# A change to a kernel

A Trainium2 kernel in Tile for eight cores. Each change is traced through the code before it is run; then its result is given, and at the end why.

## The inputs

From the reference program:

~~~python
kernel_name = 'mk_prb_d1_jaxref_r8_cccf64'
~~~

The reference program's inputs, by name, type and shape, before any split over the cores:

~~~text
L0_attn_h: bfloat16 [4, 512, 256]
L0_attn_w_q_a: bfloat16 [256, 192]
L0_attn_g_q_a: bfloat16 [192]
L0_attn_w_q_b: bfloat16 [192, 3072]
L0_attn_w_kv_a: bfloat16 [256, 128]
L0_attn_g_kv_a: bfloat16 [64]
L0_attn_w_kv_b: bfloat16 [64, 4096]
L0_attn_w_o: bfloat16 [2048, 256]
L0_ffn_router_w: bfloat16 [64, 256]
L0_ffn_w_gate: bfloat16 [64, 256, 96]
L0_ffn_w_up: bfloat16 [64, 256, 96]
L0_ffn_w_down: bfloat16 [64, 96, 256]
~~~

## The kernel

This version passes the check below.

~~~python
import numpy as np
import ml_dtypes
from concourse import mybir
import concourse.bass as bass
BF = mybir.dt.bfloat16
F32 = mybir.dt.float32
ALU = mybir.AluOpType
AF = mybir.ActivationFunctionType
AX = mybir.AxisListType
G8 = [list(range(8))]
ALL = ("core_a", "core_b", "hbm")
SCALE = 1.0 / float(np.sqrt(192.0))
def input_shard_spec():
    return {
        "L0_attn_h": (("core_a", "core_b"), None, None),
        "L0_attn_w_q_b": (None, ALL),
        "L0_attn_w_kv_b": (None, ALL),
        "L0_attn_w_o": (ALL, None),
        "L0_ffn_w_gate": (ALL, None, None),
        "L0_ffn_w_up": (ALL, None, None),
        "L0_ffn_w_down": (ALL, None, None),
    }
def _tables():
    bf = ml_dtypes.bfloat16
    p = np.arange(128)
    ident = np.eye(128)
    ones = np.ones((128, 128))
    strict = (p[:, None] < p[None, :]).astype(np.float64)
    iota1 = np.broadcast_to((np.arange(64) + 1)[None, :, None], (128, 64, 2)).reshape(128, 128)
    scan = np.broadcast_to((np.arange(8) > 0)[None, None, :], (128, 8, 8)).reshape(128, 64)
    e2 = np.concatenate([np.eye(64), np.eye(64)], 0)
    dsel = np.zeros((128, 4, 8))
    for c in range(4):
        dsel[0::2, c, 2 * c] = 1
        dsel[1::2, c, 2 * c + 1] = 1
    inv = 1.0 / 10000.0 ** (np.arange(0, 64, 2) / 64.0)
    def cs(pos):
        f = pos[..., None] * inv
        c = np.concatenate([np.cos(f), np.cos(f)], -1)
        s = np.concatenate([-np.sin(f), np.sin(f)], -1)
        return c, s
    kc, ks = cs((np.arange(4)[None, :] * 128 + p[:, None]).astype(np.float64))
    stat = np.concatenate(
        [ident, strict, iota1, scan, e2, dsel.reshape(128, 32), kc[..., 0:32].reshape(128, 128), ks.reshape(128, 256)], 1
    )
    dyn = []
    for h in range(2):
        pos = (np.arange(2)[:, None] * 256 + 2 * p[None, :] + h).reshape(256).astype(np.float64)
        c, s = cs(pos)
        r = np.arange(64)
        neg = np.where(p[None, :] > 2 * r[:, None] + h, -1e30, 0.0)
        dyn.append(np.concatenate([np.concatenate([c.T, c.T], 0), np.concatenate([s.T, s.T], 0), np.concatenate([neg, neg], 0)], 1))
    return stat.astype(bf), np.stack(dyn, 1).astype(bf)
ORDER = "a" + "mm" + "a" + "mm" + "ama" + "am" + "am" + "am" + "am" + "am" + "amm" + "am" + "am" + "mm" + "amamma" + "aaaa" + "1aaaam0"
def kernel(tc, ins, outs):
    nc = tc.nc
    from contextlib import ExitStack
    ET = mybir.EngineType
    with ExitStack() as es:
        es.enter_context(tc.manual_schedule(engines={ET.PE, ET.Activation, ET.DVE}))
        _Kernel(tc, ins, outs, es).run()
class _Kernel:
    def __init__(self, tc, ins, outs, es):
        self.tc, self.nc, self.ins, self.out, self.es = tc, tc.nc, ins, outs[0], es
        stat_np, dyn_np = _tables()
        self.stat_d = self.nc.inline_tensor(stat_np, name="cst_stat")
        self.dyn_d = self.nc.inline_tensor(dyn_np, name="cst_dyn")
        self.nstat = stat_np.shape[1]
        self.pool = es.enter_context(tc.sbuf_pool(name="sb", bufs=1))
        self.dpool = es.enter_context(tc.sbuf_pool(name="dp", bufs=1))
        self.t1p = es.enter_context(tc.sbuf_pool(name="t1p", bufs=2))
        self.ppool = es.enter_context(tc.sbuf_pool(name="pt", bufs=6))
        self.wk = es.enter_context(tc.psum_pool(name="wk", bufs=2))
        self.sp = es.enter_context(tc.psum_pool(name="sp", bufs=3))
        self.op = es.enter_context(tc.psum_pool(name="op", bufs=1))
    def W(self, dt=F32):
        return self.wk.tile([128, 512 if dt == F32 else 1024], dt, name="w", tag="w")
    def S(self, dt=F32):
        return self.sp.tile([128, 512 if dt == F32 else 1024], dt, name="s", tag="s")
    def O(self, i, dt=F32):
        return self.op.tile([128, 512 if dt == F32 else 1024], dt, name=f"o{i}", tag=f"o{i}")
    def T(self, shape, dt=BF, name=None):
        return self.pool.tile(shape, dt, name=name)
    def gather(self, dst, src, stream):
        with self.tc.collective(replica_groups=G8, shared_outs=[dst], sems=1, stream=stream) as cc:
            (s0,) = cc.sems
            n = cc.remote_dma_broadcast_einops(dst, src, remote_sem=s0, repeat="R p f -> S p R f")
            cc.wait_inc(s0, n, acquire=[dst])
    def a2a(self, dst, src, stream):
        with self.tc.collective(replica_groups=G8, shared_outs=[dst], sems=1, stream=stream) as cc:
            (s0,) = cc.sems
            n = cc.remote_dma_broadcast_einops(dst, src, remote_sem=s0, rearrange="R p S f -> S p R f")
            cc.wait_inc(s0, n, acquire=[dst])
    def run(self):
        self.fin = self.T([128, 2, 256], BF, "fin")
        self.every = self.T([128, 2, 8, 256], BF, "every")
        self.ax = self.T([128, 2, 256], F32, "ax")
        self.front()
        a = self.attention()
        m = self.moe()
        for who in ORDER:
            if who in "01":
                self.final(int(who))
            else:
                next({"a": a, "m": m}[who], None)
    def warm(self, n):
        for _ in range(n):
            self.nc.tensor.matmul(self.dm[:], self.ones[:], self.warmr[:], start=True, stop=True)
    def front(self):
        nc, T, ins = self.nc, self.T, self.ins
        x = ins["L0_attn_h"]
        wqb = ins["L0_attn_w_q_b"]
        pev = wqb[:, :].rearrange("r (i d) -> r i d", i=2)
        cst = T([128, self.nstat], BF, "cst")
        xb = T([128, 4, 256], BF, "xb")
        self.xo = xo = T([128, 2, 256], BF, "xo")
        wq0 = T([128, 384], BF, "wq0")
        wq1 = T([64, 384], BF, "wq1")
        wkv = T([64, 512], BF, "wkv")
        wo = T([128, 2, 256], BF, "wo")
        pay = T([128, 384], BF, "pay")
        rt = T([64, 256], BF, "rt")
        wqa = T([128, 2, 192], BF, "wqa")
        wkva = T([128, 2, 128], BF, "wkva")
        gq = T([128, 192], BF, "gq")
        gk = T([128, 64], BF, "gk")
        dyn = T([128, 640], BF, "dyn")
        self.wg = wg = T([128, 4, 4, 96], BF, "wg")
        self.wu = wu = T([128, 4, 4, 96], BF, "wu")
        self.wd = wd = T([96, 8, 256], BF, "wd")
        hs = nc.scalar.partition_id() % 2
        nc.sync.dma_start(out=cst[:, 0:128], in_=self.stat_d[:, 0:128])
        nc.scalar.dma_start(
            out=xo[:].unsqueeze(2),
            in_=x[0, :, :].rearrange("(j p h) f -> p j h f", j=2, h=2)[:, :, bass.ds(hs, 1), :],
        )
        nc.sync.dma_start(out=rt[:], in_=ins["L0_ffn_router_w"][:, :])
        nc.sync.dma_start(out=wq0[:], in_=wqb[0:128, :])
        nc.sync.dma_start(out=wq1[:], in_=wqb[128:192, :])
        nc.sync.dma_start(out=wkv[:], in_=ins["L0_attn_w_kv_b"][:, :])
        nc.sync.dma_start(out=xb[:], in_=x[0, :, :].rearrange("(t p) f -> p t f", p=128))
        nc.sync.dma_start(out=wqa[:], in_=ins["L0_attn_w_q_a"][:, :].rearrange("(c p) o -> p c o", c=2))
        nc.sync.dma_start(out=pay[:, 128:256].rearrange("p (i d) -> p i d", i=2), in_=pev[0:128, :, 128:192])
        nc.sync.dma_start(out=pay[64:128, 256:384].rearrange("p (i d) -> p i d", i=2), in_=pev[128:192, :, 128:192])
        nc.sync.dma_start(out=wkva[:], in_=ins["L0_attn_w_kv_a"][:, :].rearrange("(c p) o -> p c o", c=2))
        nc.sync.dma_start(out=cst[:, 128:], in_=self.stat_d[:, 128:])
        nc.sync.dma_start(out=gq[:], in_=ins["L0_attn_g_q_a"][:].unsqueeze(0).to_broadcast([128, 192]))
        nc.sync.dma_start(out=gk[:], in_=ins["L0_attn_g_kv_a"][:].unsqueeze(0).to_broadcast([128, 64]))
        nc.sync.dma_start(out=wo[:], in_=ins["L0_attn_w_o"][:, :].rearrange("(i p) o -> p i o", i=2))
        o = 0
        def cut(n):
            nonlocal o
            o += n
            return cst[:, o - n : o]
        ident, strict, iota1, scan, e2, dsel, kcos, ksin = (cut(n) for n in (128, 128, 128, 64, 64, 32, 128, 256))
        self.ident, self.strict, self.iota1, self.scan, self.e2, self.dsel = ident, strict, iota1, scan, e2, dsel
        self.qcos, self.qsin, self.neg = dyn[:, 0:256], dyn[:, 256:512], dyn[:, 512:640]
        self.warmr = T([128, 512], BF, "warmr")
        self.ones = ones = T([128, 128], BF, "ones")
        nc.vector.memset(ones[:], 1.0)
        nc.vector.memset(self.warmr[:], 1.0)
        nh = T([128, 8], F32, "nh")
        nc.gpsimd.memset(nh[:], -0.5)
        self.kk = kk = T([128, 4, 130], BF, "kk")
        nc.gpsimd.memset(kk[:, :, 128:129], 1.0)
        self.hm = T([96, 2, 4, 64, 2], BF, "hm")
        self.zs = T([128, 8, 8], BF, "zs")
        self.part = T([128, 2, 8, 256], BF, "part")
        nc.gpsimd.memset(self.zs[:], 0.0)
        nc.gpsimd.memset(self.hm[:], 0.0)
        for j in range(2):
            nc.gpsimd.memset(self.part[:, j, 4:8, :], 0.0)
        self.dm = self.O(2)
        self.warm(8)
        st = T([128, 6, 6], F32, "st")
        mv = T([128, 6, 2], F32, "mv")
        nm = T([128, 6], F32, "nm")
        ve = T([128, 6], F32, "ve")
        rs = T([128, 6], F32, "rs")
        nmr = T([128, 2], F32, "nmr")
        xc = T([128, 6, 256], BF, "xc")
        ve6 = T([128, 6], F32, "ve6")
        rr = T([128, 6], F32, "rr")
        m6 = T([128, 6], F32, "m6")
        ms = T([128, 8], F32, "ms")
        sq = T([128, 192], BF, "sq")
        pr = self.O(0, BF)
        for c in range(2):
            nc.tensor.transpose(pr[:, c * 64 : c * 64 + 64], rt[:, c * 128 : c * 128 + 128], ident[0:64, 0:64])
        wrT = T([128, 2, 64], BF, "wrT")
        nc.scalar.copy(wrT[:], pr[:, 0:128].rearrange("p (c n) -> p c n", c=2))
        pto = self.S(BF)
        for j in range(2):
            for c in range(2):
                nc.tensor.transpose(pto[:, c * 256 + j * 128 : c * 256 + j * 128 + 128], xo[:, j, c * 128 : c * 128 + 128], ident)
        xoT = T([128, 2, 256], BF, "xoT")
        nc.scalar.copy(xoT[:], pto[:, 0:512].rearrange("p (c n) -> p c n", c=2))
        for j in range(2):
            nc.vector.bn_stats(st[:, j, :], xo[:, j, :])
        for j in range(2):
            nc.vector.bn_aggr(mv[:, j, :], st[:, j, :])
        nc.vector.tensor_scalar_add(ve[:, 0:2], mv[:, 0:2, 1], 1e-5)
        nc.gpsimd.tensor_tensor(rs[:, 0:2], ve[:, 0:2], nh[:, 0:2], op=ALU.pow)
        nc.vector.tensor_scalar_mul(nm[:, 0:2], mv[:, 0:2, 0], -1.0)
        for j in range(2):
            nc.vector.tensor_scalar(xc[:, j, :], xo[:, j, :], mv[:, j, 0:1], None, op0=ALU.subtract)
        nc.vector.tensor_scalar_mul(ve6[:, 0:2], ve[:, 0:2], 1e-6)
        plg = self.O(1)
        for c in range(2):
            nc.tensor.matmul(plg[:, 256:320], ones[:], wrT[:, c, :], start=(c == 0), stop=(c == 1))
        pt = self.W(BF)
        for i in range(2):
            nc.tensor.transpose(pt[:, i * 192 : i * 192 + 128], wq0[:, i * 192 : i * 192 + 128], ident)
            nc.tensor.transpose(pt[:, i * 192 + 128 : i * 192 + 192], wq1[:, i * 192 : i * 192 + 128], ident[0:64, 0:64])
        self.warm(2)
        wsb = T([128, 64], F32, "wsb")
        nc.vector.tensor_copy(wsb[:], plg[:, 256:320])
        for j in range(2):
            for c in range(2):
                nc.tensor.matmul(plg[:, j * 64 : j * 64 + 64], xoT[:, c, j * 128 : j * 128 + 128], wrT[:, c, :], start=(c == 0), stop=(c == 1))
        ptc = self.S(BF)
        for j in range(2):
            for c in range(2):
                nc.tensor.transpose(ptc[:, c * 256 + j * 128 : c * 256 + j * 128 + 128], xc[:, j, c * 128 : c * 128 + 128], ident)
        for i in range(2):
            nc.tensor.transpose(pt[:, 384 + i * 64 : 448 + i * 64], wkv[:, i * 256 : i * 256 + 128], ident[0:64, 0:64])
            nc.tensor.transpose(pt[:, 512 + i * 64 : 576 + i * 64], wkv[:, i * 256 + 128 : i * 256 + 256], ident[0:64, 0:64])
        wT = T([128, 640], BF, "wT")
        self.xns = xns = T([128, 2, 4, 64], BF, "xns")
        lg = T([128, 2, 64], F32, "lg")
        mx = T([128, 2, 8], F32, "mx")
        Ms = T([128, 8, 2, 8], BF, "Ms")
        nb = T([128, 2], F32, "nb")
        ex = T([128, 2, 64], F32, "ex")
        em = T([128, 2, 64], F32, "em")
        Z = T([128, 2], F32, "Z")
        s8 = T([128, 2], F32, "s8")
        den = T([128, 2], F32, "den")
        rden = T([128, 2], F32, "rden")
        Ws = T([128, 8, 2, 8], BF, "Ws")
        qn = T([128, 2, 256], BF, "qn")
        nc.scalar.copy(wT[:], pt[:, 0:640])
        for j in range(2):
            nc.vector.scalar_tensor_tensor(lg[:, j, :], wsb[:], nm[:, j : j + 1], plg[:, j * 64 : j * 64 + 64], op0=ALU.mult, op1=ALU.add)
        nc.vector.tensor_tensor(nmr[:], nm[:, 0:2], rs[:, 0:2], op=ALU.mult)
        for j in range(2):
            nc.scalar.activation(xns[:, j], xo[:, j, :].rearrange("p (q c) -> p c q", c=4), AF.Identity, bias=nmr[:, j : j + 1], scale=rs[:, j : j + 1])
        for j in range(2):
            nc.vector.max(mx[:, j, :], lg[:, j, :])
        for j in range(2):
            nc.vector.tensor_scalar(Ms[:, :, j, :], lg[:, j, :].rearrange("p (s e) -> p s e", s=8), mx[:, j, 7:8], None, op0=ALU.is_ge)
        self.Mr = Mr = T([128, 8, 16], BF, "Mr")
        self.a2a(Mr[:], Ms[:].rearrange("p s j e -> p s (j e)"), "c")
        self.xall = xall = T([128, 8, 512], BF, "xall")
        self.gather(xall[:], xns[:].rearrange("p j c q -> p (j c q)"), "a")
        xcoT = T([128, 2, 256], BF, "xcoT")
        nc.vector.tensor_copy(xcoT[:], ptc[:, 0:512].rearrange("p (c n) -> p c n", c=2))
        nc.vector.scalar_tensor_tensor(nb[:], mx[:, :, 0], -1.0, rs[:, 0:2], op0=ALU.mult, op1=ALU.mult)
        for j in range(2):
            nc.scalar.activation(ex[:, j, :], lg[:, j, :], AF.Exp, bias=nb[:, j : j + 1], scale=rs[:, j : j + 1], accum_out=Z[:, j : j + 1])
        self.warm(4)
        pm = self.W()
        for i in range(2):
            wuk = wT[:, 384 + i * 64 : 448 + i * 64]
            nc.tensor.matmul(pm[:, i * 64 : i * 64 + 64], wT[:, i * 192 : i * 192 + 128], wuk, start=True, stop=True)
            nc.tensor.matmul(pm[0:64, 128 + i * 64 : 192 + i * 64], wT[:, i * 192 + 128 : i * 192 + 192], wuk, start=True, stop=True)
        nc.vector.tensor_copy(pay[:, 0:128], pm[:, 0:128])
        nc.vector.tensor_copy(pay[0:64, 256:384], pm[0:64, 128:256])
        self.wall = wall = T([128, 8, 384], BF, "wall")
        self.wvo = wvo = T([128, 8, 256], BF, "wvo")
        self.gather(wall[:], pay[:], "b")
        for hf in range(2):
            pa = slice(64 * hf, 64 * hf + 64)
            es_ = slice(4 * hf, 4 * hf + 4)
            for w_, nme in ((wg, "L0_ffn_w_gate"), (wu, "L0_ffn_w_up")):
                nc.gpsimd.tensor_copy(w_[64 * hf : 64 * hf + 1, 0, 0, 0:1], pay[64 * hf : 64 * hf + 1, 0:1])
                nc.sync.dma_start(out=w_[pa].rearrange("p e c f -> p e (c f)"), in_=ins[nme][es_, :, :].rearrange("e (p c) f -> p e (c f)", c=4))
        nc.gpsimd.tensor_copy(wd[0:1, 0, 0:1], pay[0:1, 256:257])
        nc.sync.dma_start(out=wd[:], in_=ins["L0_ffn_w_down"][:, :, :].rearrange("e f o -> f e o"))
        nc.scalar.dma_start(out=dyn[:].unsqueeze(1), in_=self.dyn_d[:, bass.ds(hs, 1), :])
        pq = self.S()
        for j in range(2):
            for c in range(2):
                nc.tensor.matmul(pq[:, j * 192 : j * 192 + 192], xcoT[:, c, j * 128 : j * 128 + 128], wqa[:, c, :], start=(c == 0), stop=(c == 1))
        for j in range(2):
            nc.scalar.activation(sq[:], pq[:, j * 192 : j * 192 + 192], AF.Square, accum_out=ms[:, j : j + 1])
        pm2 = self.O(0)
        for i in range(2):
            nc.tensor.matmul(pm2[i * 64 : i * 64 + 64, 0:256], wT[:, 512 + i * 64 : 576 + i * 64], wo[:, i, :], start=True, stop=True)
        self.warm(7)
        for t in range(2, 6):
            nc.vector.bn_stats(st[:, t, :], xb[:, t - 2, :])
        for t in range(2, 6):
            nc.vector.bn_aggr(mv[:, t, :], st[:, t, :])
        nc.vector.tensor_scalar_mul(nm[:, 2:6], mv[:, 2:6, 0], -1.0)
        nc.vector.tensor_scalar_add(ve[:, 2:6], mv[:, 2:6, 1], 1e-5)
        nc.gpsimd.tensor_tensor(rs[:, 2:6], ve[:, 2:6], nh[:, 2:6], op=ALU.pow)
        self.slots_a()
        self.slots_b()
        self.warm(2)
        nc.vector.scalar_tensor_tensor(m6[:, 0:2], ms[:, 0:2], 1.0 / 192, ve6[:, 0:2], op0=ALU.mult, op1=ALU.add)
        nc.gpsimd.tensor_tensor(rr[:, 0:2], m6[:, 0:2], nh[:, 0:2], op=ALU.pow)
        nc.vector.tensor_scalar_mul(ve6[:, 2:6], ve[:, 2:6], 1e-6)
        self.slots_c()
        self.build_D(0, 3)
        for j in range(2):
            nc.vector.scalar_tensor_tensor(qn[:, j, 0:192], pq[:, j * 192 : j * 192 + 192], rr[:, j : j + 1], gq[:], op0=ALU.mult, op1=ALU.mult)
        nc.vector.tensor_copy(qn[:, :, 192:256], qn[:, :, 128:192])
        self.build_D(3, 5)
        for j in range(2):
            nc.vector.scalar_tensor_tensor(
                em[:, j, :].rearrange("p (s e) -> p s e", s=8),
                ex[:, j, :].rearrange("p (s e) -> p s e", s=8),
                1.0,
                Ms[:, :, j, :],
                op0=ALU.mult,
                op1=ALU.mult,
                accum_out=s8[:, j : j + 1],
            )
        nc.vector.scalar_tensor_tensor(den[:], Z[:], 1e-20, s8[:], op0=ALU.mult, op1=ALU.add)
        nc.vector.reciprocal(rden[:], den[:])
        for j in range(2):
            nc.vector.tensor_scalar(Ws[:, :, j, :], em[:, j, :].rearrange("p (s e) -> p s e", s=8), rden[:, j : j + 1], None, op0=ALU.mult)
        self.build_D(5, 8)
        self.Wr = Wr = T([128, 8, 16], BF, "Wr")
        self.a2a(Wr[:], Ws[:].rearrange("p s j e -> p s (j e)"), "c")
        ptb = self.W(BF)
        xcT = T([128, 2, 512], BF, "xcT")
        for t in range(2, 6):
            nc.scalar.activation(xc[:, t, :], xb[:, t - 2, :], AF.Identity, bias=nm[:, t : t + 1])
        for t in range(4):
            for c in range(2):
                nc.tensor.transpose(ptb[:, c * 512 + t * 128 : c * 512 + t * 128 + 128], xc[:, 2 + t, c * 128 : c * 128 + 128], ident)
        self.qT = qT = T([128, 2, 256], BF, "qT")
        for c in range(2):
            nc.scalar.copy(xcT[:, c], ptb[:, c * 512 : c * 512 + 512])
        pkv = self.O(1)
        for t in range(4):
            for c in range(2):
                nc.tensor.matmul(pkv[:, t * 128 : t * 128 + 128], xcT[:, c, t * 128 : t * 128 + 128], wkva[:, c, :], start=(c == 0), stop=(c == 1))
        pqt = self.S(BF)
        for j in range(2):
            for c in range(2):
                nc.tensor.transpose(pqt[:, c * 256 + j * 128 : c * 256 + j * 128 + 128], qn[:, j, c * 128 : c * 128 + 128], ident)
        self.warm(5)
        pkv3 = pkv[:].rearrange("p (t d) -> p t d", t=4)
        for t in range(4):
            nc.scalar.activation(sq[:, 0:64], pkv3[:, t, 0:64], AF.Square, accum_out=ms[:, 2 + t : 3 + t])
        kp = T([128, 4, 64], F32, "kp")
        k1 = T([128, 4, 64], F32, "k1")
        k2 = T([128, 4, 64], F32, "k2")
        nc.scalar.copy(qT[:], pqt[:, 0:512].rearrange("p (c n) -> p c n", c=2))
        for t in range(4):
            nc.scalar.activation(kp[:, t, :], pkv3[:, t, 64:128], AF.Copy, scale=rs[:, 2 + t : 3 + t])
        pvo = T([128, 256], BF, "pvo")
        nc.scalar.copy(pvo[:], pm2[:, 0:256])
        self.gather(wvo[:], pvo[:], "b")
        nc.vector.scalar_tensor_tensor(m6[:, 2:6], ms[:, 2:6], 1.0 / 64, ve6[:, 2:6], op0=ALU.mult, op1=ALU.add)
        nc.gpsimd.tensor_tensor(rr[:, 2:6], m6[:, 2:6], nh[:, 2:6], op=ALU.pow)
        self.psw = psw = T([128, 8, 2, 2, 64], BF, "psw")
        for s, src, cp in ((0, wall[:, :, 128:256], nc.vector.tensor_copy), (1, wall[:, :, 256:384], nc.vector.tensor_copy)):
            lo = 64 * s
            v = src[lo:128].rearrange("p r (i t f) -> p r i t f", i=2, t=2)
            dst = psw[lo:128, :, s].rearrange("p r i (t f) -> p r i t f", t=2)
            for t in range(2):
                cp(dst[:, :, :, t, :], v[:, :, :, 1 - t, :])
        kc3 = kcos.rearrange("p (t d) -> p t d", t=4).unsqueeze(2).to_broadcast([128, 4, 2, 32])
        ks3 = ksin.rearrange("p (t d) -> p t d", t=4)
        nc.vector.tensor_tensor(k1[:].rearrange("p t (a d) -> p t a d", a=2), kp[:].rearrange("p t (a d) -> p t a d", a=2), kc3, op=ALU.mult)
        nc.vector.tensor_tensor(k2[:, :, 0:32], kp[:, :, 32:64], ks3[:, :, 0:32], op=ALU.mult)
        nc.vector.tensor_tensor(k2[:, :, 32:64], kp[:, :, 0:32], ks3[:, :, 32:64], op=ALU.mult)
        for t in range(4):
            nc.vector.scalar_tensor_tensor(kk[:, t, 64:128], pkv3[:, t, 0:64], rr[:, 2 + t : 3 + t], gk[:], op0=ALU.mult, op1=ALU.mult)
        nc.vector.tensor_tensor(kk[:, :, 0:64], k1[:], k2[:], op=ALU.add)
        self.kT = T([128, 2, 512], BF, "kT")
    def keys_T(self):
        nc, kk, kT = self.nc, self.kk, self.kT
        pkt = self.O(2, BF)
        for a in (1, 0):
            for t in range(4):
                for hf in range(2):
                    nc.tensor.transpose(pkt[64 * hf : 64 * hf + 64, a * 512 + t * 128 : a * 512 + t * 128 + 128], kk[:, t, a * 64 : a * 64 + 64], self.ident)
        nc.scalar.copy(kT[:, 0], pkt[:, 0:512])
        nc.vector.tensor_copy(kT[:, 1], pkt[:, 512:1024])
    def slots_a(self):
        nc, T, Mr = self.nc, self.T, self.Mr
        M5 = Mr[:].rearrange("p (b h) (j e) -> p b h j e", h=2, j=2)
        S2 = T([128, 4, 2, 8], BF, "S2")
        pre = T([128, 64], BF, "pre")
        nc.vector.tensor_tensor(S2[:], M5[:, :, 0], M5[:, :, 1], op=ALU.add)
        nc.vector.tensor_copy(self.zs[:, :, 1:8], S2[:].rearrange("p b j e -> p e (b j)")[:, :, 0:7])
        nc.vector.tensor_tensor_scan(pre[:], self.scan, self.zs[:].rearrange("p e k -> p (e k)"), 0.0, op0=ALU.mult, op1=ALU.add)
        self.S2, self.pre = S2, pre
    def slots_b(self):
        nc, S2, pre = self.nc, self.S2, self.pre
        self.pc = pc = self.W()
        nc.tensor.matmul(pc[:, 0:64], self.strict, S2[:].rearrange("p b j e -> p (b j e)"), start=True, stop=False)
        nc.tensor.matmul(pc[:, 0:64], self.ones[:], pre[:].rearrange("p (e k) -> p k e", e=8), start=False, stop=True)
    def slots_c(self):
        nc, T, Mr = self.nc, self.T, self.Mr
        cnt = T([128, 4, 2, 16], F32, "cnt")
        Pp = T([128, 4, 2, 16], BF, "Pp")
        M4 = Mr[:].rearrange("p (b h) f -> p b h f", h=2)
        pc3 = self.pc[:, 0:64].rearrange("p (b f) -> p b f", b=4)
        nc.vector.tensor_copy(cnt[:, :, 0, :], pc3)
        nc.vector.tensor_tensor(cnt[:, :, 1, :], pc3, M4[:, :, 0], op=ALU.add)
        nc.vector.scalar_tensor_tensor(
            Pp[:].rearrange("p b h f -> p (b h f)"),
            cnt[:].rearrange("p b h f -> p (b h f)"),
            1.0,
            Mr[:].rearrange("p r f -> p (r f)"),
            op0=ALU.add,
            op1=ALU.mult,
        )
        self.Pv = Pp[:].rearrange("p b h (j e) -> p (b h) j e", j=2)
        self.D = {}
        self.tiles = [(2 * b + h, j) for b in range(2) for j in range(2) for h in range(2)]
    def build_D(self, a, b):
        io3 = self.iota1.rearrange("p (s e) -> p s e", e=2).unsqueeze(1).to_broadcast([128, 4, 64, 2])
        for r, j in self.tiles[a:b]:
            d = self.dpool.tile([128, 4, 64, 2], BF, name=f"D{r}_{j}")
            pv = self.Pv[:, r, j, :].rearrange("p (c e) -> p c e", e=2).unsqueeze(2).to_broadcast([128, 4, 64, 2])
            self.nc.vector.tensor_tensor(d[:], io3, pv, op=ALU.is_equal)
            self.D[r, j] = d
    def moe(self):
        nc, T, D, tiles = self.nc, self.T, self.D, self.tiles
        nt = len(tiles)
        pg = [self.W(), self.W()]
        for n_, (r, j) in enumerate(tiles):
            for c in range(4):
                for hf in range(2):
                    nc.tensor.matmul(
                        pg[c // 2][64 * hf : 64 * hf + 64, (c % 2) * 256 : (c % 2) * 256 + 256],
                        self.xall[:, r, j * 256 + c * 64 : j * 256 + c * 64 + 64],
                        D[r, j][:].rearrange("p c s e -> p (c s e)")[:, hf * 256 : hf * 256 + 256],
                        start=(n_ == 0 and c % 2 == 0),
                        stop=(n_ == nt - 1),
                        skip_group_check=True,
                    )
            if n_ % 2:
                yield
        xbT = T([128, 4, 256], BF, "xbT")
        for h in range(2):
            nc.scalar.copy(xbT[:, 2 * h : 2 * h + 2, :], pg[h][:].rearrange("p (c n) -> p c n", c=2))
        pw = self.W()
        for c in range(4):
            for n_, (r, j) in enumerate(tiles):
                nc.tensor.matmul(
                    pw[:, c * 8 : c * 8 + 8],
                    D[r, j][:, c].rearrange("p s e -> p (s e)"),
                    self.Wr[:, r, j * 8 : j * 8 + 8],
                    start=(n_ == 0),
                    stop=(n_ == nt - 1),
                )
        ws0 = T([128, 32], F32, "ws0")
        wsl = T([128, 4], F32, "wsl")
        nc.vector.tensor_tensor(ws0[:], pw[:, 0:32], self.dsel, op=ALU.mult)
        nc.vector.reduce_sum(wsl[:], ws0[:].rearrange("p (c e) -> p c e", c=4), axis=AX.X)
        yield
        xbv = xbT[:].rearrange("p k (c s e) -> p k c e s", c=2, e=2)
        pgu = [self.W(), self.W()]
        for e in range(4):
            for k, w_ in enumerate((self.wg, self.wu)):
                for c in range(4):
                    for hf in range(2):
                        pa = slice(64 * hf, 64 * hf + 64)
                        nc.tensor.matmul(
                            pgu[hf][0:96, k * 256 + e * 64 : k * 256 + e * 64 + 64],
                            w_[pa, e, c, :],
                            xbv[pa, c, e // 2, e % 2, :],
                            start=(c == 0),
                            stop=(c == 3),
                        )
            if e == 1:
                yield
        th = T([96, 2, 256], F32, "th")
        ga = T([96, 2, 256], F32, "ga")
        hm = self.hm
        for hf in range(2):
            nc.scalar.activation(th[:, hf, :], pgu[hf][0:96, 0:256], AF.Tanh, scale=0.5)
        for hf in range(2):
            nc.vector.scalar_tensor_tensor(ga[:, hf, :], th[:, hf, :], 1.0, pgu[hf][0:96, 0:256], op0=ALU.add, op1=ALU.mult)
            gav = ga[:, hf, :].rearrange("p (c e s) -> p c e s", c=2, e=2)
            puv = pgu[hf][0:96, 256:512].rearrange("p (c e s) -> p c e s", c=2, e=2)
            for el in range(2):
                nc.vector.scalar_tensor_tensor(hm[:, el, 2 * hf : 2 * hf + 2, :, el], gav[:, :, el], 0.5, puv[:, :, el], op0=ALU.mult, op1=ALU.mult)
        yield
        DT = T([128, 4, nt, 128], BF, "DT")
        def dt(c):
            pd = self.W(BF)
            for q, (r, j) in enumerate(tiles):
                nc.tensor.transpose(pd[:, q * 128 : q * 128 + 128], D[r, j][:, c].rearrange("p s e -> p (s e)"), self.ident)
            nc.vector.tensor_copy(DT[:, c].rearrange("p q n -> p (q n)"), pd[:])
        dt(0)
        yield
        dt(1)
        yield
        yb = T([128, 4, 256], BF, "yb")
        for c2 in range(2):
            py = self.W()
            for c1 in range(2):
                for i in range(2):
                    c = 2 * c2 + c1
                    nc.tensor.matmul(py[:, c1 * 256 : c1 * 256 + 256], hm[:, i, c].rearrange("p s e -> p (s e)"), self.wd[:, 2 * c + i, :], start=(i == 0), stop=(i == 1))
            for c1 in range(2):
                c = 2 * c2 + c1
                if c1:
                    nc.scalar.activation(yb[:, c, :], py[:, c1 * 256 : c1 * 256 + 256], AF.Copy, scale=wsl[:, c : c + 1])
                else:
                    nc.vector.tensor_scalar(yb[:, c, :], py[:, c1 * 256 : c1 * 256 + 256], wsl[:, c : c + 1], None, op0=ALU.mult)
        yield
        dt(2)
        yield
        dt(3)
        yield
        self.moe_ = moe = T([128, 2, 256], BF, "moe")
        for j in (1, 0):
            for r2 in range(2):
                pp = self.W()
                for r1 in range(2):
                    r = 2 * r2 + r1
                    for c in range(4):
                        nc.tensor.matmul(pp[:, r1 * 256 : r1 * 256 + 256], DT[:, c, tiles.index((r, j)), :], yb[:, c, :], start=(c == 0), stop=(c == 3))
                nc.vector.tensor_copy(self.part[:, j, 2 * r2 : 2 * r2 + 2, :].rearrange("p r f -> p (r f)"), pp[:])
                yield
            with self.tc.collective(replica_groups=G8, shared_outs=[moe[:, j, :]], shared_ins=[self.part[:, j]], sems=1, stream="ca"[j]) as cc:
                (s0,) = cc.sems
                n = cc.remote_dma_broadcast_einops(moe[:, j, :], self.part[:, j], remote_sem=s0, reduce="R p S f -> S p f", op=ALU.add)
                cc.wait_inc(s0, n, acquire=[moe[:, j, :]], acquire_for_writing=[self.part[:, j]])
            yield
    def queries(self):
        nc, T, wall, qT, t1p, psw = self.nc, self.T, self.wall, self.qT, self.t1p, self.psw
        self.X = X = T([128, 8, 256], BF, "X")
        self.Y = Y = T([128, 8, 256], BF, "Y")
        qc2 = self.qcos.unsqueeze(1).to_broadcast([128, 2, 256])
        qs2 = self.qsin.unsqueeze(1).to_broadcast([128, 2, 256])
        for g in range(4):
            P1, PA, P2 = (self.O(0), self.O(1), self.O(2)) if g % 2 else (self.S(), self.S(), self.S())
            for i in range(2):
                r = 2 * g + i
                cs_ = slice(i * 256, i * 256 + 256)
                nc.tensor.matmul(P1[:, cs_], wall[:, r, 128:256], qT[:, 0, :], start=True, stop=False)
                nc.tensor.matmul(PA[:, cs_], wall[:, r, 0:128], qT[:, 0, :], start=True, stop=False)
                nc.tensor.matmul(P1[:, cs_], wall[64:128, r, 256:384], qT[64:128, 1, :], start=False, stop=True)
                nc.tensor.matmul(PA[:, cs_], wall[0:64, r, 256:384], qT[0:64, 1, :], start=False, stop=True)
            for i in range(2):
                r = 2 * g + i
                cs_ = slice(i * 256, i * 256 + 256)
                nc.tensor.matmul(P2[:, cs_], psw[:, r, 0].rearrange("p i f -> p (i f)"), qT[:, 0, :], start=True, stop=False)
                nc.tensor.matmul(P2[:, cs_], psw[64:128, r, 1].rearrange("p i f -> p (i f)"), qT[64:128, 1, :], start=False, stop=True)
            if g == 0:
                self.keys_T()
            t1 = t1p.tile([128, 2, 256], BF, name="t1")
            t2 = t1p.tile([128, 2, 256], BF, name="t2")
            Xg = X[:, 2 * g : 2 * g + 2, :]
            nc.vector.tensor_tensor(t1[:], P1[:].rearrange("p (i n) -> p i n", i=2), qc2, op=ALU.mult)
            nc.scalar.copy(Y[:, 2 * g : 2 * g + 2, :], PA[:].rearrange("p (i n) -> p i n", i=2))
            if g < 2:
                nc.vector.tensor_tensor(t2[:], P2[:].rearrange("p (i n) -> p i n", i=2), qs2, op=ALU.mult)
            else:
                tb = t1p.tile([128, 2, 256], BF, name="tb")
                nc.scalar.copy(tb[:], P2[:].rearrange("p (i n) -> p i n", i=2))
                nc.vector.tensor_tensor(t2[:], tb[:], qs2, op=ALU.mult)
            nc.vector.tensor_tensor(Xg, t1[:], t2[:], op=ALU.add)
            yield
    def attention(self):
        nc, T, X, kT, kk = self.nc, self.T, None, self.kT, self.kk
        yield from self.queries()
        X, Y = self.X, self.Y
        neg, e2 = self.neg, self.e2
        def home(hd):
            return (hd // 8, hd % 8) if hd % 8 < 7 else (2, hd // 8)
        pend = None
        for j in (1, 0):
            O = [self.O(i) for i in range(3)]
            fresh = [True] * 3
            units = [(0, 128, None), (1, 128, None), (2, 128, 0), (3, 64, 0)] if j else [(0, 128, 0), (1, 64, 0)]
            rl = T([128, 16], F32, f"rl{j}")
            on = T([128, 16, 64], BF, f"on{j}")
            oT = T([128, 8, 128], BF, f"oT{j}")
            def pv(un, kt, nq, ck, Ps):
                for hf in range(2):
                    for a in range(4):
                        bk, sl = home(2 * (ck * 4 + a) + hf)
                        dst = O[bk][:, sl * 65 : sl * 65 + 65]
                        nc.tensor.matmul(
                            dst if nq == 128 else dst[64:128],
                            Ps[hf][:, a * nq : a * nq + nq],
                            kk[:, kt, 64:129],
                            start=fresh[bk],
                            stop=un == len(units) - 1,
                            skip_group_check=True,
                        )
                        fresh[bk] = False
                if un < len(units) - 1:
                    return
                for bk, n, sl, h0 in ((ck, 7, 0, 8 * ck), (2, 1, ck, 8 * ck + 7)):
                    ov = O[bk][:, sl * 65 : (sl + n) * 65].rearrange("p (a d) -> p a d", d=65)
                    nc.vector.reciprocal(rl[:, h0 : h0 + n], ov[:, :, 64])
                    nc.vector.tensor_tensor(on[:, h0 : h0 + n, :], ov[:, :, 0:64], rl[:, h0 : h0 + n].unsqueeze(2).to_broadcast([128, n, 64]), op=ALU.mult)
            def outp(ck):
                pot = self.W(BF)
                for r in range(4):
                    nc.tensor.transpose(pot[:, r * 128 : r * 128 + 128], on[:, 8 * ck + 2 * r : 8 * ck + 2 * r + 2, :].rearrange("p a d -> p (a d)"), self.ident)
                nc.vector.tensor_copy(oT[:, 4 * ck : 4 * ck + 4].rearrange("p r n -> p (r n)"), pot[:, 0:512])
            last = None
            for ck in range(2):
                pr_ = slice(ck * 4, ck * 4 + 4)
                for un, (kt, nq, dg) in enumerate(units):
                    ps = [self.S(), self.S()]
                    q0 = j * 128 + (128 - nq)
                    svs = [ps[hf][:, 0 : 4 * nq].rearrange("p (a n) -> p a n", a=4) for hf in range(2)]
                    pas = [slice(64 * hf, 64 * hf + 64) for hf in range(2)]
                    ksl = slice(kt * 128, kt * 128 + 128)
                    for hf in range(2):
                        nc.tensor.matmul(svs[hf], kT[pas[hf], 0, ksl], X[pas[hf], pr_, q0 : q0 + nq], start=True, stop=False)
                    if dg is not None:
                        for hf in range(2):
                            nc.tensor.matmul(svs[hf][:, :, 0:64], neg[pas[hf], :], e2[pas[hf], :].unsqueeze(1).to_broadcast([64, 4, 64]), start=False, stop=False)
                    for hf in range(2):
                        nc.tensor.matmul(svs[hf], kT[pas[hf], 1, ksl], Y[pas[hf], pr_, q0 : q0 + nq], start=False, stop=True)
                    Ps = []
                    for hf in range(2):
                        P = self.ppool.tile([128, 512], BF, name="P")
                        nc.scalar.activation(P[:, 0 : 4 * nq], ps[hf][:, 0 : 4 * nq], AF.Exp, scale=SCALE)
                        Ps.append(P)
                    if pend is not None:
                        pend()
                    pend = lambda a=(un, kt, nq, ck, Ps), f=pv: f(*a)
                    yield
                    if last is not None and un == 1:
                        last()
                        last = None
                last = lambda ck=ck, f=outp: f(ck)
            pend()
            pend = None
            last()
            yield
            pf = self.W()
            for r in range(8):
                nc.tensor.matmul(pf[:, 0:256], oT[:, r, :], self.wvo[:, r, :], start=(r == 0), stop=(r == 7))
            nc.vector.tensor_tensor(self.ax[:, j, :], pf[:, 0:256], self.xo[:, j, :], op=ALU.add)
            yield
    def final(self, j):
        nc = self.nc
        nc.vector.tensor_tensor(self.fin[:, j, :], self.ax[:, j, :], self.moe_[:, j, :], op=ALU.add)
        self.gather(self.every[:, j], self.fin[:, j, :], "b")
        ov = self.out[:, :, :].rearrange("b (j p h) f -> j p b h f", j=2, h=2)
        nc.sync.dma_start(out=ov[j], in_=self.every[:, j].rearrange("p (b h) f -> p b h f", h=2))
~~~

## The check

Each version is built for the chip and then run in the instruction-level simulator with its race detector on. The run must end, and the outputs must be finite and agree with the reference within bounds. A version can fail by a data race, a semaphore race, a deadlock, NaN or inf, wrong values, a read of memory that it has not written, or a refusal by the build. The simulator fills memory that was never written with NaN and refuses most reads of bytes that still belong to an earlier tile. Tile gives a tile its slot at its first write; tiles of one tag take their slots in the order in which the code first writes them, while other ready work may be reordered; a deadlock over slots is found when the kernel is built.

## Change 1, to the kernel above

~~~diff
--- before.py
+++ after.py
@@ -51,7 +51,7 @@
         neg = np.where(p[None, :] > 2 * r[:, None] + h, -1e30, 0.0)
         dyn.append(np.concatenate([np.concatenate([c.T, c.T], 0), np.concatenate([s.T, s.T], 0), np.concatenate([neg, neg], 0)], 1))
     return stat.astype(bf), np.stack(dyn, 1).astype(bf)
-ORDER = "a" + "mm" + "a" + "mm" + "ama" + "am" + "am" + "am" + "am" + "am" + "amm" + "am" + "am" + "mm" + "amamma" + "aaaa" + "1aaaam0"
+ORDER = "mmammamaaamamamamamamamaammmaamammaaa1a0"
 def kernel(tc, ins, outs):
     nc = tc.nc
     from contextlib import ExitStack
@@ -331,7 +331,7 @@
         for t in range(4):
             for c in range(2):
                 nc.tensor.transpose(ptb[:, c * 512 + t * 128 : c * 512 + t * 128 + 128], xc[:, 2 + t, c * 128 : c * 128 + 128], ident)
-        self.qT = qT = T([128, 2, 256], BF, "qT")
+        self.qT = qT = T([128, 3, 256], BF, "qT")
         for c in range(2):
             nc.scalar.copy(xcT[:, c], ptb[:, c * 512 : c * 512 + 512])
         pkv = self.O(1)
@@ -342,14 +342,17 @@
         for j in range(2):
             for c in range(2):
                 nc.tensor.transpose(pqt[:, c * 256 + j * 128 : c * 256 + j * 128 + 128], qn[:, j, c * 128 : c * 128 + 128], ident)
-        self.warm(5)
         pkv3 = pkv[:].rearrange("p (t d) -> p t d", t=4)
         for t in range(4):
             nc.scalar.activation(sq[:, 0:64], pkv3[:, t, 0:64], AF.Square, accum_out=ms[:, 2 + t : 3 + t])
         kp = T([128, 4, 64], F32, "kp")
         k1 = T([128, 4, 64], F32, "k1")
         k2 = T([128, 4, 64], F32, "k2")
-        nc.scalar.copy(qT[:], pqt[:, 0:512].rearrange("p (c n) -> p c n", c=2))
+        nc.gpsimd.memset(qT[64:128, 1, :], 0.0)
+        nc.gpsimd.memset(qT[0:64, 2, :], 0.0)
+        nc.scalar.copy(qT[:, 0, :], pqt[:, 0:256])
+        nc.scalar.copy(qT[0:64, 1, :], pqt[0:64, 256:512])
+        nc.scalar.copy(qT[64:128, 2, :], pqt[64:128, 256:512])
         for t in range(4):
             nc.scalar.activation(kp[:, t, :], pkv3[:, t, 64:128], AF.Copy, scale=rs[:, 2 + t : 3 + t])
         pvo = T([128, 256], BF, "pvo")
@@ -358,6 +361,7 @@
         nc.vector.scalar_tensor_tensor(m6[:, 2:6], ms[:, 2:6], 1.0 / 64, ve6[:, 2:6], op0=ALU.mult, op1=ALU.add)
         nc.gpsimd.tensor_tensor(rr[:, 2:6], m6[:, 2:6], nh[:, 2:6], op=ALU.pow)
         self.psw = psw = T([128, 8, 2, 2, 64], BF, "psw")
+        nc.gpsimd.memset(psw[0:64, :, 1], 0.0)
         for s, src, cp in ((0, wall[:, :, 128:256], nc.vector.tensor_copy), (1, wall[:, :, 256:384], nc.vector.tensor_copy)):
             lo = 64 * s
             v = src[lo:128].rearrange("p r (i t f) -> p r i t f", i=2, t=2)
@@ -541,13 +545,13 @@
                 cs_ = slice(i * 256, i * 256 + 256)
                 nc.tensor.matmul(P1[:, cs_], wall[:, r, 128:256], qT[:, 0, :], start=True, stop=False)
                 nc.tensor.matmul(PA[:, cs_], wall[:, r, 0:128], qT[:, 0, :], start=True, stop=False)
-                nc.tensor.matmul(P1[:, cs_], wall[64:128, r, 256:384], qT[64:128, 1, :], start=False, stop=True)
-                nc.tensor.matmul(PA[:, cs_], wall[0:64, r, 256:384], qT[0:64, 1, :], start=False, stop=True)
+                nc.tensor.matmul(P1[:, cs_], wall[:, r, 256:384], qT[:, 2, :], start=False, stop=True)
+                nc.tensor.matmul(PA[:, cs_], wall[:, r, 256:384], qT[:, 1, :], start=False, stop=True)
             for i in range(2):
                 r = 2 * g + i
                 cs_ = slice(i * 256, i * 256 + 256)
                 nc.tensor.matmul(P2[:, cs_], psw[:, r, 0].rearrange("p i f -> p (i f)"), qT[:, 0, :], start=True, stop=False)
-                nc.tensor.matmul(P2[:, cs_], psw[64:128, r, 1].rearrange("p i f -> p (i f)"), qT[64:128, 1, :], start=False, stop=True)
+                nc.tensor.matmul(P2[:, cs_], psw[:, r, 1].rearrange("p i f -> p (i f)"), qT[:, 2, :], start=False, stop=True)
             if g == 0:
                 self.keys_T()
             t1 = t1p.tile([128, 2, 256], BF, name="t1")
~~~

### Trace

1. The diff, hunk by hunk.
 - `ORDER` becomes `"mmammamaaamamamamamamamaammmaamammaaa1a0"`. This moves PE, ACT and DVE program order, and so the order of first writes under tags `w`, `s`, `o0`..`o2`.
 - `qT` grows from `[128, 2, 256]` to `[128, 3, 256]`, 512 bytes more per partition.
 - `self.warm(5)` goes. It only wrote `dm` (tag `o2`).
 - The single `qT` copy becomes two GpSimd memsets and three ACT copies.
 - A GpSimd memset of `psw[0:64, :, 1]` is added.
 - Three matmuls per core block now contract over 128 partitions.

2. Does the new order run both generators far enough? `attention` yields 4 times in `queries`. For j=1 it yields 8 times in the units, once after the second `outp` and once after `ax`, which makes 14. For j=0 it yields 4+1+1, which makes 20. `moe` yields 4 in the gather loop, then after `wsl` (5), at `e == 1` (6), after `hm` (7), `dt(0)` (8), `dt(1)` (9), `yb` (10), `dt(2)` (11) and `dt(3)` (12). Then j=1 gives 13, 14 and 15 (collective), and j=0 gives 16, 17 and 18. The new string holds a1..a20 and m1..m18: m1 m2 a1 m3 m4 a2 m5 a3 a4 a5, pairs m6 a6 through m12 a12, a13, m13 m14 m15, a14 a15, m16 a16, m17 m18, a17 a18 a19, `1`, a20, `0`.

3. Are the finals fed? `final(1)` reads `ax[:, 1]`, written in a14, and `moe_[:, 1]`, acquired in m15; both come earlier. `final(0)` reads `ax[:, 0]` from a20, immediately before, and `moe_[:, 0]` from m18. `self.moe_` is bound at the start of m13. Both finals find their producers under the right names.

4. Can tag `w` (two slots) deadlock? The front takes `pt`, `pm`, `pc`, `ptb`. `pc` is last read in `slots_c`, and `ptb` by the `xcT` copies; both are issued before m1. m1 takes `pg[0]`, `pg[1]`, held until the `xbT` copies at the head of m5. Between m1 and m5 run a1 and a2, which are `queries` steps using only S and O. `pw` is first written after the `xbT` copies are issued.
 m6 takes both `pgu`, held until `hm` in m7. Only a6 lies between, a unit of j=1, ck=0. Does a6 call `outp`? `last` is set only after ck=0 ends (units a5..a8) and fires on resuming after un=1 of ck=1, that is at the head of a11. So a6 takes no `w`.

5. The remaining `w` users: `pot` in a11 (between m11 and m12), `pot` in a13, `pf` in a14, two `pot` in a19, and `pf` in a20. On the other side `dt`'s `pd`, `py` and `pp` are each written and read within one step. No step leaves a `w` tile open across another user, so each slot wait points to instructions already issued. The three manually ordered engines follow one program order, which leaves no cycle here.

6. Tags `s` and `o`: g=0 and g=2 take three S, g=1 and g=3 take O(0..2), and `keys_T` takes O(2) in g=0. Only attention uses them after the front, and its internal order is unchanged. O(2) passes from `dm`; the last `warm` is now `self.warm(2)` after `slots_b`, still before `pkt`. `dm` is never read, so the deleted five matmuls take no data with them.

7. Does moving m1, m2 ahead of a1 read something early? m1 needs `xall` (acquired in the front's stream "a" gather) and `D`, all eight built by `build_D(5, 8)` in the front. m5 needs `Wr`, requested in the front. m6 needs `wg`, `wu`, and m10 needs `wd`; their DMAs are issued in the front. Collective order is the same on every core: m18's "c" reduction now precedes `final(1)`'s "b" gather, and neither depends on the other. It closes.

8. `qT` bytes. Plane 0 is written in full from `pqt[:, 0:256]`. Plane 1: partitions 0:64 from `pqt[0:64, 256:512]`, 64:128 zero. Plane 2: 64:128 from `pqt[64:128, 256:512]`, 0:64 zero. Every byte of the three planes is written. Is the upper half the rope part? `qn[:, :, 192:256]` copies columns 128:192, so `pqt` partitions 64:128 repeat 0:64, as the old code used. The memsets and copies touch disjoint partitions, and Tile's tracked reads wait on both. The GpSimd memsets write SBUF only; PSUM is read by ACT, which the Trainium skill's PSUM page permits while barring GpSimd.

9. Could zero times garbage give NaN? `wall[:, r, 256:384]` comes from `pay[:, 256:384]`. Partitions 64:128 are written by the `pev[128:192, ...]` DMA, 0:64 by the copy of `pm[0:64, 128:256]`. Both are finite. P1 with plane 2 then contributes exactly the old upper half, and PA with plane 1 the old lower half.

10. `psw[:, r, 1]`: the s=1 copies write partitions 64:128, the new memset 0:64, for all r, i and 64 columns. Both are issued in the front, before `queries` reads. Operands match at 128 partitions, both starting at 0. The memset waits on nothing; even queued after the `rr` pow, that waits on DVE's earlier `m6`. No cycle.

11. Accumulation: in P1, i=0 starts on columns 0:256 and finishes before i=1's `start=True` on 256:512. The Trainium skill's PSUM page says a starting matmul clears the bank's written bits but not its data, so the finished half survives. PA and P2 lie in other banks and behave alike.

12. Weighing: no fault was found. The riskiest new access is the 128-row read of `psw[:, r, 1]` with `qT[:, 2, :]`, whose unused halves would be unwritten; `nc.gpsimd.memset(psw[0:64, :, 1], 0.0)` and `nc.gpsimd.memset(qT[0:64, 2, :], 0.0)` close it. The forecast is a pass, with leftover risk in builder behaviour over slots.

Verdict before the run: it passes the check (chance of passing: 88 in 100).

### Result

The version passed the check.

## Why change 1 passed

A near version read memory that it had not written, or went out of bounds:

~~~text
concourse.bass_interp.WorkerFailure: Worker process crashed during simulation: 1 (exit code 1), 2 (exit code 1), 5 (exit code 1), 6 (exit code 1), 8 (exit code 1)
Worker 1 raised RuntimeError: Attempt to read data for sbuf tensor ax_119 (id: 8) accessed memory that's uninitialized
(The other workers' errors are in this exception's `raised`, and on stderr.)
~~~

From that version to this one:

~~~diff
--- before.py
+++ after.py
@@ -52,5 +52,5 @@
         dyn.append(np.concatenate([np.concatenate([c.T, c.T], 0), np.concatenate([s.T, s.T], 0), np.concatenate([neg, neg], 0)], 1))
     return stat.astype(bf), np.stack(dyn, 1).astype(bf)
-ORDER = "mm" + "a" + "mm" + "a" + "m" + "aa" + "a" + "mamamamamamamma" + "m" + "a" + "m" + "amam" + "aaam" + "1" + "a" + "0"
+ORDER = "mmammamaaamamamamamamamaammmaamammaaa1a0"
 def kernel(tc, ins, outs):
     nc = tc.nc
~~~

`final(j)` reads `self.ax[:, j, :]`, and `attention` writes that half only in the segment before the matching `yield`. The generator yields 4 times in `queries`, 8 + 1 + 1 for j=1 and 4 + 1 + 1 for j=0. So `ax[:, 1]` is written by the 14th "a" and `ax[:, 0]` by the 20th.

The new `ORDER` holds 20 "a" and 18 "m". a14 and m15 precede `1`; `aaa1a0` puts a20 directly before `0`, after m18. Both halves of `ax` and of `moe_` therefore have producers before they are read.

The near version's `ORDER` holds 18 "m" but only 19 "a". Its last, before `0`, is a19, which fills the two `pot` tiles and stops ahead of `pf`. `ax[:, 0]` is never written, and `final(0)` reads it: "Attempt to read data for sbuf tensor ax_119 (id: 8) accessed memory that's uninitialized". `next(..., None)` raises nothing for a generator left unfinished.

The deciding rule, from the code and the message: the string must resume each generator through the segment that writes what the next final reads. The widened matmuls hold because the memsets fill `qT[64:128, 1, :]`, `qT[0:64, 2, :]` and `psw[0:64, :, 1]`.

On a chip. No chip run of this version is shown, and a pass in the simulator leaves that open.

The trace in hindsight. The forecast was right. Steps 2 and 3 decided it: 20 and 18 yields, counted against the string, with a20 before `0`. The near run confirms that this count matters.

Step 7 has one false word: m18's reduction "now precedes" `final(1)`'s gather. In the first kernel's string the 18th "m" lies in `amamma`, already before `1`, so that order did not change. Step 1 also claims too much: the new string changes the order of first writes under tag `w` only. After the front, `moe` takes only `W` tiles and `attention` keeps its own order, so tags `s` and `o0`..`o2` keep theirs, as step 6 says. The other steps hold on recount.

The pass settles the doubt over `w` slots (a11, a13, a14, a19, a20 against the `moe` steps). It also settles that the zeroed halves are written before they are read. Step 12 named that 128-row read as riskiest, though the near version broke at the count of step 2.

To carry over. When a string drives generators through `next(..., None)`, count each generator's yields and the letters up to every consumer. Here one missing letter raised nothing while the code was traced and left the last output segment unwritten; only the simulator's refused read showed it.
